# A change to a kernel

A Trainium2 kernel in Tile for eight cores. Each change is traced through the code before it is run; then its result is given, and at the end why.

## The inputs

From the reference program:

~~~python
kernel_name = 'mk_prb_d1_jaxref_r4_d640e3'
~~~

The reference program's inputs, by name, type and shape, before any split over the cores:

~~~text
L0_attn_hidden_states: bfloat16 [16, 512, 256]
L0_attn_up_w: bfloat16 [512, 256]
L0_attn_gate_w: bfloat16 [512, 256]
L0_attn_conv_w: bfloat16 [512, 4]
L0_attn_conv_b: bfloat16 [512]
L0_attn_q_w: bfloat16 [64, 512]
L0_attn_k_w: bfloat16 [64, 512]
L0_attn_g_w: bfloat16 [64, 512]
L0_attn_g_b: bfloat16 [64]
L0_attn_tau_w: bfloat16 [64, 512]
L0_attn_tau_b: bfloat16 [64]
L0_attn_ig_w1: bfloat16 [16, 512]
L0_attn_ig_w2: bfloat16 [512, 16]
L0_attn_ig_b2: bfloat16 [512]
L0_attn_residual_weight: bfloat16 [512]
L0_attn_norm_weight: bfloat16 [512]
L0_attn_down_w: bfloat16 [256, 512]
L0_ffn_w1_w: bfloat16 [1024, 256]
L0_ffn_w1_s: bfloat16 [1024]
L0_ffn_w2_w: bfloat16 [1024, 256]
L0_ffn_w2_s: bfloat16 [1024]
L0_ffn_h1_w: bfloat16 [1024, 1024]
L0_ffn_h1_s: bfloat16 [1024]
L0_ffn_h2_w: bfloat16 [1024, 1024]
L0_ffn_h2_s: bfloat16 [1024]
L0_ffn_w3_w: bfloat16 [256, 1024]
L0_ffn_w3_s: bfloat16 [256]
~~~

## The kernel

This version passes the check below. Lines that stand in the diff are not repeated here, as marked.

~~~python
import numpy as np
import ml_dtypes
from concourse import mybir
from concourse.bass import AP
BF = mybir.dt.bfloat16
F = mybir.dt.float32
U8 = mybir.dt.uint8
AF = mybir.ActivationFunctionType
OP = mybir.AluOpType
ALL8 = ("core_a", "core_b", "hbm")
def input_shard_spec():
    return {
        "L0_attn_hidden_states": (ALL8, None, None),
        "L0_ffn_w1_w": (ALL8, None),
        "L0_ffn_w2_w": (ALL8, None),
        "L0_ffn_h1_w": (ALL8, None),
        "L0_ffn_h2_w": (ALL8, None),
        "L0_ffn_w3_w": (None, ALL8),
    }
LEVELS_FINE = (16, 8, 4, 2, 1)
def _masks():
    m = np.zeros((128, 6, 32), np.uint8)
    j = np.arange(32)[:, None]
    i = np.arange(32)[None, :]
    for n, h in enumerate(LEVELS_FINE):
        ok = (j // (2 * h) == i // (2 * h)) & (j % (2 * h) < h) & (i % (2 * h) >= h)
        m[:, n, :] = np.tile(ok, (4, 1))
    m[:, 5, :] = np.tile(j == i, (4, 1))
    return m
def kernel(tc, ins, outs):
    nc = tc.nc
    V, G, S, T = nc.vector, nc.gpsimd, nc.scalar, nc.tensor
    A = lambda n: ins["L0_attn_" + n]
    W = lambda n: ins["L0_ffn_" + n]
    import contextlib
    with contextlib.ExitStack() as es:
        p = es.enter_context(tc.sbuf_pool(name="main", bufs=1))
        wk = es.enter_context(tc.sbuf_pool(name="work", bufs=2))
        pp = es.enter_context(tc.psum_pool(name="psum", bufs=1))
        def mm():
# ... lines 41 to 46 stand in the diff
        w12 = p.tile([128, 2, 256], BF, name="w12")
        upw = p.tile([128, 4, 256], BF, name="upw", tag="sh0")
        h1w = p.tile([128, 1024], BF, name="h1w", tag="sh1")
        qkgt = p.tile([128, 2, 512], BF, name="qkgt", tag="sh2")
        gatew = p.tile([128, 4, 256], BF, name="gatew", tag="sh3")
        ig1w = p.tile([16, 512], BF, name="ig1w")
        ig2w = p.tile([128, 4, 16], BF, name="ig2w")
        h2w = p.tile([128, 1024], BF, name="h2w", tag="sh4")
        w3w = p.tile([128, 2, 128], BF, name="w3w")
        downw = p.tile([128, 2, 512], BF, name="downw", tag="sh5")
        NV = 52
        vrow = p.tile([NV, 128], BF, name="vrow")
        cwb = p.tile([128, 4, 4], BF, name="cwb")
        msk = p.tile([128, 6, 32], U8, name="msk")
        off = {}
        r0 = 0
        vsrc = {}
        for nm, src, n in (("cb", A("conv_b"), 4), ("s1", W("w1_s"), 8), ("s2", W("w2_s"), 8), ("sh1", W("h1_s"), 8),
                           ("sh2", W("h2_s"), 8), ("s3", W("w3_s"), 2), ("igb", A("ig_b2"), 4),
                           ("rw", A("residual_weight"), 4), ("nw", A("norm_weight"), 4)):
            off[nm] = r0
            vsrc[nm] = (vrow[r0:r0 + n, :], src.rearrange("(t p) -> t p", p=128))
            r0 += n
        for nm in ("g_b", "tau_b"):
            off[nm] = r0
# ... lines 72 to 122 stand in the diff
        xn = p.tile([128, 8, 256], BF, name="xn", tag="sh8")
        xnT = p.tile([128, 2, 1024], BF, name="xnT")
        mA = p.tile([128, 4, 128], BF, name="mA")
        mB = p.tile([128, 8, 128], BF, name="mB", tag="sh6")
        mC = p.tile([128, 10, 128], BF, name="mC", tag="sh7")
# ... lines 128 to 133 stand in the diff
            for a in range(2):
                for c in range(4):
# ... lines 136 to 216 stand in the diff
                for kt in range(2):
                    T.matmul(ps[:], lhsT=eA[:, m, 2 * w + kt, :], rhs=xnT[:, kt, b * 512:b * 512 + 512], start=kt == 0, stop=kt == 1)
# ... lines 219 to 281 stand in the diff
                T.matmul(ps[:], lhsT=ig2T[:, t * 128:t * 128 + 128], rhs=zs[b][:], start=True, stop=True)
# ... lines 283 to 372 stand in the diff
                    sl = slice(64 * b, 64 * b + 64)
                    po = 32 * (n % 4)
                    T.matmul(ps[b][po:po + 32, o + (n // 4) * 32:o + (n // 4) * 32 + 32], lhsT=L[sl, n * 32:n * 32 + 32],
                             rhs=R[sl, n * 32:n * 32 + 32], start=True, stop=True, tile_position=(64 * b, po))
        def fine_out(ps, o, n):
# ... lines 378 to 458 stand in the diff
~~~

## The check

Each version is built for the chip and then run in the instruction-level simulator with its race detector on. The run must end, and the outputs must be finite and agree with the reference within bounds. A version can fail by a data race, a semaphore race, a deadlock, NaN or inf, wrong values, a read of memory that it has not written, or a refusal by the build. The simulator fills memory that was never written with NaN and refuses most reads of bytes that still belong to an earlier tile. Tile gives a tile its slot at its first write; tiles of one tag take their slots in the order in which the code first writes them, while other ready work may be reordered; a deadlock over slots is found when the kernel is built.

## Change 1, to the kernel above

~~~diff
--- before.py
+++ after.py
@@ -41,6 +41,8 @@
             return pp.tile([128, 512], F, tag="mm", bufs=6, name="mm")
         def tp(shape, dt):
             return pp.tile(shape, dt, tag="tp", bufs=2, name="tp")
+        EN = mybir.EngineType
+        es.enter_context(tc.manual_schedule(engines={EN.Activation, EN.DVE, EN.PE, EN.Pool, EN.SP}))
         ident = p.tile([128, 128], BF, name="ident")
         x_sb = p.tile([128, 8, 256], BF, name="x_sb")
         xv = A("hidden_states").rearrange("b (t p) d -> p b t d", p=128)
@@ -72,51 +74,56 @@
             for b in range(2):
                 vsrc[nm, b] = (vrow[r0:r0 + 1, 64 * b:64 * b + 64], A(nm).rearrange("(o k) -> o k", o=1))
             r0 += 1
-        Q = nc.sync.dma_start
+        col = lambda nm, i=0: vec[:, off[nm] + i:off[nm] + i + 1]
+        Q, Q2 = nc.sync.dma_start, nc.scalar.dma_start
         Q(out=x_sb[:, 0:4, :], in_=xv[:, 0])
-        Q(out=x_sb[:, 4:8, :], in_=xv[:, 1])
-        Q2 = nc.scalar.dma_start
         Q2(out=ident[:], in_=nc.inline_tensor(np.eye(128, dtype=ml_dtypes.bfloat16), name="identity_c")[:, :])
         Q(out=w12[:, 0], in_=W("w1_w")[:, :])
         Q2(out=w12[:, 1], in_=W("w2_w")[:, :])
         Q(out=upw[:], in_=A("up_w").rearrange("(t p) i -> p t i", p=128))
-        Q2(out=h1w[:], in_=W("h1_w")[:, :])
-        Q3 = nc.gpsimd.dma_start
-        Q3(out=cwb[:], in_=A("conv_w").rearrange("(t p) w -> p t w", p=128))
-        for q, k in ((Q, "cb"), (Q2, "s1"), (Q, "s2"), (Q2, "s3"), (Q, "sh1"), (Q2, "sh2"), (Q, "igb"), (Q2, "rw"), (Q, "nw"),
-                     (Q2, ("g_b", 0)), (Q2, ("g_b", 1)), (Q2, ("tau_b", 0)), (Q2, ("tau_b", 1))):
-            q(out=vsrc[k][0], in_=vsrc[k][1])
+        Q(out=x_sb[:, 4:8, :], in_=xv[:, 1])
         Q(out=gatew[:], in_=A("gate_w").rearrange("(t p) i -> p t i", p=128))
+        Q(out=h1w[:], in_=W("h1_w")[:, :])
+        Q(out=cwb[:], in_=A("conv_w").rearrange("(t p) w -> p t w", p=128))
+        for k in ("cb", "s1", "s2", "s3", "sh1", "sh2", "igb", "rw", "nw", ("g_b", 0), ("g_b", 1), ("tau_b", 0), ("tau_b", 1)):
+            Q(out=vsrc[k][0], in_=vsrc[k][1])
+        Q(out=h2w[:], in_=W("h2_w")[:, :])
+        Q(out=w3w[:], in_=W("w3_w").rearrange("(t p) c -> p t c", p=128))
         for n, nm in enumerate(("q_w", "k_w", "g_w", "tau_w")):
             Q(out=qkgt[64 * (n % 2):64 * (n % 2) + 64, n // 2, :], in_=A(nm)[:, :])
-        Q(out=h2w[:], in_=W("h2_w")[:, :])
-        Q(out=w3w[:], in_=W("w3_w").rearrange("(t p) c -> p t c", p=128))
         Q(out=ig1w[:], in_=A("ig_w1")[:, :])
         Q(out=ig2w[:], in_=A("ig_w2").rearrange("(t p) r -> p t r", p=128))
+        Q(out=downw[:], in_=A("down_w").rearrange("(t p) d -> p t d", p=128))
         Q(out=msk[:], in_=nc.inline_tensor(_masks(), name="level_masks_c")[:, :, :])
-        Q(out=downw[:], in_=A("down_w").rearrange("(t p) d -> p t d", p=128))
+        epsc = p.tile([128, 1], F, name="epsc")
+        V.memset(epsc[:], 1e-5)
+        warm = p.tile([128, 1], F, name="warm")
+        S.activation(warm[:], epsc[:], AF.Ln)
+        mhalf = p.tile([128, 8], F, name="mhalf")
+        V.memset(mhalf[:], -0.5)
+        lnc = p.tile([128, 1], F, name="lnc")
+        V.memset(lnc[:], float(8 * np.log(2.0)))
+        ones1 = p.tile([128, 2], BF, name="ones1")
+        V.memset(ones1[:], 1.0)
+        onesf = p.tile([128, 1], F, name="onesf")
+        V.memset(onesf[:], 1.0)
+        xT = p.tile([128, 4, 2, 516], BF, name="xT", tag="r2")
+        V.memset(xT[:, :, :, 0:4], 0.0)
         ones_bd = p.tile([128, 128], BF, name="ones_bd")
         V.memset(ones_bd[:], 0.0)
         V.memset(ones_bd[0:64, 0:64], 1.0)
         V.memset(ones_bd[64:128, 64:128], 1.0)
-        ones1 = p.tile([128, 2], BF, name="ones1")
-        V.memset(ones1[:], 1.0)
-        onesf = p.tile([128, 1], F, name="onesf")
-        V.memset(onesf[:], 1.0)
-        mhalf = p.tile([128, 8], F, name="mhalf")
-        V.memset(mhalf[:], -0.5)
-        lnc = p.tile([128, 1], F, name="lnc")
-        V.memset(lnc[:], float(8 * np.log(2.0)))
         igA = p.tile([128, 4, 32], BF, name="igA")
         V.memset(igA[:], 0.0)
         igB = p.tile([128, 4, 4, 32], BF, name="igB")
         V.memset(igB[:], 0.0)
-        xT = p.tile([128, 4, 2, 516], BF, name="xT", tag="r2")
-        V.memset(xT[:, :, :, 0:4], 0.0)
         fd = p.tile([128, 2, 4, 32], BF, name="fd")
-        V.memset(fd[:], 0.0)
         AT = p.tile([128, 2, 4, 512], BF, name="AT")
-        es.enter_context(tc.manual_schedule(engines={mybir.EngineType.Activation}))
+        G.memset(fd[:], 0.0)
+        for b in range(2):
+            base = AT[:, b, 0, 0:128]
+            (ps_, pn_), (is_, in_) = base.ap
+            G.memset(AP(base.tensor, base.offset, [(ps_, pn_), (640, 4), (is_, in_)]), 0.0)
         st = p.tile([128, 8, 6], F, name="st")
         mv = p.tile([128, 8, 2], F, name="mv")
         rstd = p.tile([128, 8], F, name="rstd")
@@ -128,6 +135,13 @@
         eA = p.tile([128, 8, 4, 128], BF, name="eA", tag="r1")
         eB = p.tile([128, 8, 8, 128], BF, name="eB", tag="r0")
         eC = p.tile([128, 8, 10, 128], BF, name="eC")
+        shT = p.tile([128, 4, 2, 512], BF, name="shT")
+        sg = p.tile([128, 4, 2, 512], BF, name="sg")
+        hA = p.tile([128, 8, 1024], BF, name="hA")
+        hB = p.tile([128, 8, 1024], BF, name="hB")
+        vec = p.tile([128, NV], F, name="vec")
+        cw = p.tile([128, 4, 4], F, name="cw")
+        gbh = p.tile([128, 5], F, name="gbh")
         def transposed(src, name, idx, eng):
             out = p.tile([128, 2, 512], BF, name=name)
             ps = tp([128, 2, 4, 128], BF)
@@ -136,81 +150,50 @@
                     T.transpose(ps[:, a, c, :], idx(src, a, c), ident[:])
             eng(out[:], ps[:].rearrange("p a c d -> p a (c d)"))
             return out
-        for b in range(2):
+        def stats(b):
             for t in range(4 * b, 4 * b + 4):
                 V.bn_stats(st[:, t, :], x_sb[:, t, :])
                 V.bn_aggr(mv[:, t, :], st[:, t, :])
             sl = slice(4 * b, 4 * b + 4)
-            V.tensor_scalar(rstd[:, sl], mv[:, sl, 1], 1e-5, None, op0=OP.add)
-            G.tensor_tensor(rstd[:, sl], rstd[:, sl], mhalf[:, 0:4], op=OP.pow)
+            S.activation(rstd[:, sl], mv[:, sl, 1], AF.Ln, bias=epsc[:, 0:1])
+            S.activation(rstd[:, sl], rstd[:, sl], AF.Exp, scale=-0.5)
+        def normed(b):
             for t in range(4 * b, 4 * b + 4):
                 V.tensor_scalar(xn[:, t, :], x_sb[:, t, :], mv[:, t, 0:1], rstd[:, t:t + 1], op0=OP.subtract, op1=OP.mult)
-            if b == 0:
-                ps = tp([128, 4, 128], BF)
-                for n in range(4):
-                    T.transpose(ps[:, n, :], w12[:, n // 2, (n % 2) * 128:(n % 2) * 128 + 128], ident[:])
-                S.copy(mA[:], ps[:])
-                upT = transposed(upw, "upT", lambda s, a, c: s[:, c, a * 128:a * 128 + 128], S.copy)
+        def xnT_of(b):
             ps = tp([128, 2, 4, 128], BF)
+            for t in range(4):
+                for kt in range(2):
+                    T.transpose(ps[:, kt, t, :], xn[:, 4 * b + t, kt * 128:kt * 128 + 128], ident[:])
+            S.copy(xnT[:, 0, 512 * b:512 * b + 512], ps[:, 0].rearrange("p t c -> p (t c)"))
+            V.tensor_copy(xnT[:, 1, 512 * b:512 * b + 512], ps[:, 1].rearrange("p t c -> p (t c)"))
+        def up(t, b, ev):
+            ps = mm()
             for kt in range(2):
-                for t in range(4):
-                    T.transpose(ps[:, kt, t, :], xn[:, 4 * b + t, kt * 128:kt * 128 + 128], ident[:])
-            S.copy(xnT[:, :, 512 * b:512 * b + 512], ps[:].rearrange("p k t c -> p k (t c)"))
-            if b == 0:
-                ps = tp([128, 8, 128], BF)
-                for n in range(8):
-                    T.transpose(ps[:, n, :], h1w[:, n * 128:n * 128 + 128], ident[:])
-                S.copy(mB[:], ps[:])
-        vec = p.tile([128, NV], F, name="vec")
-        ps = tp([128, NV], BF)
-        T.transpose(ps[:], vrow[:], ident[0:NV, 0:NV])
-        V.tensor_copy(vec[:], ps[:])
-        cw = p.tile([128, 4, 4], F, name="cw")
-        V.tensor_copy(cw[:], cwb[:])
-        col = lambda nm, i=0: vec[:, off[nm] + i:off[nm] + i + 1]
-        shT = p.tile([128, 4, 2, 512], BF, name="shT")
-        convs = []
-        for t in range(4):
-            for b in range(2):
-                ps = mm()
-                for kt in range(2):
-                    T.matmul(ps[:], lhsT=upT[:, kt, t * 128:t * 128 + 128], rhs=xnT[:, kt, b * 512:b * 512 + 512], start=kt == 0, stop=kt == 1)
-                S.copy(xT[:, t, b, 4:516], ps[:])
+                T.matmul(ps[:], lhsT=upT[:, kt, t * 128:t * 128 + 128], rhs=xnT[:, kt, b * 512:b * 512 + 512], start=kt == 0, stop=kt == 1)
+            ev(xT[:, t, b, 4:516], ps[:])
+        def gate(t, b):
+            ps = mm()
+            for kt in range(2):
+                T.matmul(ps[:], lhsT=gateT[:, kt, t * 128:t * 128 + 128], rhs=xnT[:, kt, b * 512:b * 512 + 512], start=kt == 0, stop=kt == 1)
+            S.activation(sg[:, t, b, :], ps[:], AF.Silu)
+        cvs = {}
+        def conv(t):
             E = G if t == 2 else V
-            c0 = wk.tile([128, 2, 512], BF, name="c0" if t != 2 else "c0p", bufs=2 if t != 2 else 1)
+            c0 = cvs[t] = wk.tile([128, 2, 512], BF, name=f"c0_{t}", bufs=1)
             c1 = wk.tile([128, 2, 512], BF, name="c1" if t != 2 else "c1p", bufs=1)
-            for j in range(4):
-                dst = c0 if j == 0 else c1
-                E.tensor_scalar(dst[:], xT[:, t, :, 1 + j:513 + j], cw[:, t, j:j + 1], None, op0=OP.mult)
-                if j:
-                    E.tensor_tensor(c0[:], c0[:], c1[:], op=OP.add)
-            convs.append(c0)
+            if t == 2:
+                E.tensor_scalar(c0[:], xT[:, t, :, 1:513], cw[:, t, 0:1], col("cb", t), op0=OP.mult, op1=OP.add)
+            else:
+                S.activation(c0[:], xT[:, t, :, 1:513], AF.Identity, bias=col("cb", t), scale=cw[:, t, 0:1])
+            yield
+            for j in range(1, 4):
+                E.tensor_scalar(c1[:], xT[:, t, :, 1 + j:513 + j], cw[:, t, j:j + 1], None, op0=OP.mult)
+                yield
+                E.tensor_tensor(c0[:], c0[:], c1[:], op=OP.add)
+                yield
         def conv_silu(t):
-            S.activation(shT[:, t], convs[t][:], AF.Silu, bias=col("cb", t))
-        with tc.collective(replica_groups=[list(range(8))], shared_outs=[eA[:], eB[:], eC[:]], sems=3) as cc:
-            for i, (sem, e, m) in enumerate(zip(cc.sems, (eA, eB, eC), (mA, mB, mC))):
-                if i == 2:
-                    ps = tp([128, 8, 128], BF)
-                    for n in range(8):
-                        T.transpose(ps[:, n, :], h2w[:, n * 128:n * 128 + 128], ident[:])
-                    V.tensor_copy(mC[:, 0:8], ps[:])
-                    for n in range(2):
-                        V.tensor_scalar(w3w[:, n, :], w3w[:, n, :], col("s3", n), None, op0=OP.mult)
-                    ps = tp([128, 2, 128], BF)
-                    for n in range(2):
-                        T.transpose(ps[:, n, :], w3w[:, n, :], ident[:])
-                    V.tensor_copy(mC[:, 8:10], ps[:])
-                n = cc.remote_dma_broadcast_einops(e[:], m[:], remote_sem=sem, repeat="R p f g -> S p R f g")
-                cc.wait_inc(sem, n, acquire=[e[:]])
-        gateT = transposed(gatew, "gateT", lambda s, a, c: s[:, c, a * 128:a * 128 + 128], V.tensor_copy)
-        sg = p.tile([128, 4, 2, 512], BF, name="sg")
-        def gate(t):
-            for b in range(2):
-                ps = mm()
-                for kt in range(2):
-                    T.matmul(ps[:], lhsT=gateT[:, kt, t * 128:t * 128 + 128], rhs=xnT[:, kt, b * 512:b * 512 + 512], start=kt == 0, stop=kt == 1)
-                S.activation(sg[:, t, b, :], ps[:], AF.Silu)
-        hA = p.tile([128, 8, 1024], BF, name="hA")
+            S.activation(shT[:, t], cvs[t][:], AF.Silu)
         def l1(b, m):
             pa, pb = mm(), mm()
             for w, ps in ((0, pa), (1, pb)):
@@ -219,63 +202,228 @@
             sil = wk.tile([128, 512], BF, name="sil", bufs=3)
             S.activation(sil[:], pa[:], AF.Silu, scale=col("s1", m))
             V.scalar_tensor_tensor(hA[:, m, b * 512:b * 512 + 512], pb[:], col("s2", m), sil[:], op0=OP.mult, op1=OP.mult)
-        gate(0)
-        conv_silu(0)
-        gate(1)
-        l1(0, 0)
-        l1(0, 1)
-        conv_silu(1)
-        gate(2)
-        l1(0, 2)
-        l1(0, 3)
-        conv_silu(3)
-        gate(3)
-        wT = transposed(qkgt, "wT", lambda s, a, c: s[:, a, c * 128:c * 128 + 128], V.tensor_copy)
-        for m in range(4, 8):
+        def take(gen, n):
+            for _ in range(n):
+                if next(gen, 0) == 0:
+                    return
+        with tc.collective(replica_groups=[list(range(8))], shared_outs=[eA[:], eB[:], eC[:]], sems=3) as cc:
+            def share(i, e, m):
+                n = cc.remote_dma_broadcast_einops(e[:], m[:], remote_sem=cc.sems[i], repeat="R p f g -> S p R f g")
+                cc.wait_inc(cc.sems[i], n, acquire=[e[:]])
+            ps = tp([128, 4, 128], BF)
+            for n in range(4):
+                T.transpose(ps[:, n, :], w12[:, n // 2, (n % 2) * 128:(n % 2) * 128 + 128], ident[:])
+            S.copy(mA[:], ps[:])
+            share(0, eA, mA)
+            stats(0)
+            normed(0)
+            upT = transposed(upw, "upT", lambda s, a, c: s[:, c, a * 128:a * 128 + 128], S.copy)
+            xnT_of(0)
+            ps = tp([128, 8, 128], BF)
+            for n in range(8):
+                T.transpose(ps[:, n, :], h1w[:, n * 128:n * 128 + 128], ident[:])
+            S.copy(mB[:], ps[:])
+            share(1, eB, mB)
+            stats(1)
+            normed(1)
+            for t in range(4):
+                up(t, 0, S.copy)
+            gateT = transposed(gatew, "gateT", lambda s, a, c: s[:, c, a * 128:a * 128 + 128], S.copy)
+            xnT_of(1)
+            ps = tp([128, NV], BF)
+            T.transpose(ps[:], vrow[:], ident[0:NV, 0:NV])
+            V.tensor_copy(vec[:], ps[:])
+            V.tensor_copy(cw[:], cwb[:])
+            c_ = {t: conv(t) for t in range(4)}
+            up(2, 1, V.tensor_copy)
+            take(c_[2], 7)
+            up(0, 1, V.tensor_copy)
+            take(c_[0], 3)
+            up(1, 1, S.copy)
+            up(3, 1, S.copy)
+            gate(0, 0)
+            gate(1, 0)
+            take(c_[0], 2)
+            ps = tp([128, 8, 128], BF)
+            for n in range(8):
+                T.transpose(ps[:, n, :], h2w[:, n * 128:n * 128 + 128], ident[:])
+            S.copy(mC[:, 0:8], ps[:])
+            take(c_[0], 2)
+            take(c_[1], 1)
+            for n in range(2):
+                V.tensor_scalar(w3w[:, n, :], w3w[:, n, :], col("s3", n), None, op0=OP.mult)
+            gate(2, 0)
+            gate(3, 0)
+            ps = tp([128, 2, 128], BF)
+            for n in range(2):
+                T.transpose(ps[:, n, :], w3w[:, n, :], ident[:])
+            S.copy(mC[:, 8:10], ps[:])
+            take(c_[1], 2)
+            conv_silu(0)
+            share(2, eC, mC)
+        for t in range(4):
+            gate(t, 1)
+        take(c_[1], 1)
+        for m in range(8):
             l1(0, m)
-        conv_silu(2)
-        gbh = p.tile([128, 5], F, name="gbh")
+            if m < 4:
+                take(c_[1], 1)
+            if m == 3:
+                conv_silu(1)
+                take(c_[3], 1)
+            if m > 3:
+                take(c_[3], 1)
+            if m == 5:
+                wT = transposed(qkgt, "wT", lambda s, a, c: s[:, a, c * 128:c * 128 + 128], S.copy)
         V.tensor_scalar(gbh[:, 0:1], col("tau_b"), 0.5, None, op0=OP.mult)
         V.tensor_scalar(gbh[:, 1:5], vec[:, off["igb"]:off["igb"] + 4], 0.5, None, op0=OP.mult)
-        pg = {}
-        for n in (2, 3, 1, 0):
+        for m in range(8):
+            l1(1, m)
+            if m < 2:
+                take(c_[3], 1)
+            if m == 2:
+                conv_silu(3)
+            if m == 5:
+                conv_silu(2)
+            if m == 3:
+                V.tensor_copy(igB[:, :, :, 0:16], ig2w[:].unsqueeze(2).to_broadcast([128, 4, 4, 16]))
+                ps = tp([128, 4, 16], BF)
+                for c in range(4):
+                    T.transpose(ps[:, c, :], ig1w[:, c * 128:c * 128 + 128], ident[0:16, 0:16])
+                V.tensor_copy(igA[:, :, 0:16], ps[:])
+            if m == 6:
+                ig2T = p.tile([128, 512], BF, name="ig2T")
+                ps = tp([128, 4, 128], BF)
+                for c in range(4):
+                    T.transpose(ps[:, c, :], igB[:, c].rearrange("p g r -> p (g r)"), ident[:])
+                S.copy(ig2T[:], ps[:].rearrange("p c d -> p (c d)"))
+        hC = hA
+        outb = p.tile([128, 8, 256], BF, name="outb", tag="sh8")
+        acc = p.tile([128, 8, 256], F, name="acc")
+        queue = []
+        def hidden_group(src, dst, e, snm, m, t0, t1):
+            def mms():
+                ps = mm()
+                for k in range(8):
+                    T.matmul(ps[:, 0:t1 - t0], lhsT=e[:, m, k, :], rhs=src[:, k, t0:t1], start=k == 0, stop=k == 7)
+                return ps
+            return mms, lambda ps: S.activation(dst[:, m, t0:t1], ps[:, 0:t1 - t0], AF.Gelu, scale=col(snm, m))
+        def final_group(tt):
+            def mms():
+                ps = mm()
+                for k in range(8):
+                    T.matmul(ps[:, 0:256], lhsT=hC[:, k, tt * 128:tt * 128 + 128], rhs=eC[:, k, 8:10, :].rearrange("p a c -> p (a c)"), start=k == 0, stop=k == 7)
+                return ps
+            return mms, lambda ps: V.tensor_add(outb[:, tt, :], ps[:, 0:256], acc[:, tt, :])
+        for b in range(2):
+            queue += [hidden_group(hA, hB, eB, "sh1", m, 512 * b, 512 * b + 512) for m in range(8)]
+        queue += [hidden_group(hB, hC, eC, "sh2", m, 0, 512) for m in range(8)]
+        held = []
+        def ffn(n=1, hold=False):
+            for _ in range(min(n, len(queue))):
+                mms, ev = queue.pop(0)
+                ps = mms()
+                held.append((ev, ps))
+            if not hold:
+                release()
+        def release():
+            while held:
+                ev, ps = held.pop(0)
+                ev(ps)
+        tau = p.tile([128, 512], F, name="tau", tag="sh0")
+        u = p.tile([128, 512], F, name="u", tag="sh1")
+        g = p.tile([128, 512], F, name="g", tag="sh3")
+        lg = p.tile([128, 512], F, name="lg", tag="sh6")
+        gt = p.tile([128, 512], F, name="gt", tag="sh4")
+        c = p.tile([128, 512], F, name="c", tag="sh2")
+        kf = p.tile([128, 512], F, name="kf", tag="sh7")
+        nn = p.tile([128, 512], F, name="nn")
+        ksq = p.tile([128, 512], BF, name="ksq")
+        qs = p.tile([128, 512], BF, name="qs")
+        kn = p.tile([128, 512], BF, name="kn")
+        def proj(n):
             ps = mm()
-            for kt in range(4):
+            for kt in (0, 1, 3, 2):
                 for b in range(2):
                     T.matmul(ps[64 * b:64 * b + 64, :], lhsT=wT[:, n // 2, kt * 128 + (n % 2) * 64:kt * 128 + (n % 2) * 64 + 64],
-                             rhs=shT[:, kt, b, :], start=kt == 0, stop=kt == 3)
-            pg[n] = ps
-        tau = p.tile([128, 512], F, name="tau", tag="sh0")
-        u = p.tile([128, 512], F, name="u", tag="sh1")
-        V.tensor_scalar(u[:], pg[2][:], col("g_b"), None, op0=OP.add)
-        S.activation(tau[:], pg[3][:], AF.Tanh, bias=gbh[:, 0:1], scale=0.5)
+                             rhs=shT[:, kt, b, :], start=kt == 0, stop=kt == 2)
+            return ps
+        pt = proj(3)
+        S.activation(tau[:], pt[:], AF.Tanh, bias=gbh[:, 0:1], scale=0.5)
+        pg = proj(2)
+        V.tensor_scalar(u[:], pg[:], col("g_b"), None, op0=OP.add)
         V.tensor_scalar(tau[:], tau[:], 0.5, 0.5, op0=OP.mult, op1=OP.add)
-        ksq = p.tile([128, 512], BF, name="ksq")
-        S.square(ksq[:], pg[1][:])
-        kf = p.tile([128, 512], F, name="kf", tag="sh2")
-        V.tensor_copy(kf[:], pg[1][:])
-        qs = p.tile([128, 512], BF, name="qs")
-        V.tensor_scalar(qs[:], pg[0][:], 0.5 * 64 ** -0.5, None, op0=OP.mult)
-        ps = tp([128, 4, 16], BF)
-        for c in range(4):
-            T.transpose(ps[:, c, :], ig1w[:, c * 128:c * 128 + 128], ident[0:16, 0:16])
-        V.tensor_copy(igA[:, :, 0:16], ps[:])
-        V.tensor_copy(igB[:, :, :, 0:16], ig2w[:].unsqueeze(2).to_broadcast([128, 4, 4, 16]))
-        ig2T = p.tile([128, 512], BF, name="ig2T")
-        ps = tp([128, 4, 128], BF)
-        for c in range(4):
-            T.transpose(ps[:, c, :], igB[:, c].rearrange("p g r -> p (g r)"), ident[:])
-        V.tensor_copy(ig2T[:], ps[:].rearrange("p c d -> p (c d)"))
+        S.activation(g[:], pg[:], AF.Softplus, bias=col("g_b"))
+        pk = proj(1)
+        S.square(ksq[:], pk[:])
+        V.tensor_copy(kf[:], pk[:])
+        pq = proj(0)
+        V.tensor_scalar(lg[:], g[:], 2.0 ** -63, None, op0=OP.max)
+        V.tensor_mul(gt[:], g[:], tau[:])
+        V.tensor_scalar(qs[:], pq[:], 0.5 * 64 ** -0.5, None, op0=OP.mult)
+        S.activation(lg[:], lg[:], AF.Ln)
+        V.tensor_tensor_scan(c[:], onesf[:].to_broadcast([128, 512]), gt[:], 0.0, op0=OP.mult, op1=OP.add)
+        pn = tp([128, 512], F)
+        T.matmul(pn[:], lhsT=ones_bd[:], rhs=ksq[:], start=True, stop=True)
+        ffn(6, hold=True)
+        V.tensor_scalar(nn[:], pn[:], 1e-24, None, op0=OP.max)
+        S.activation(nn[:], nn[:], AF.Ln, scale=65536.0)
+        nref = p.tile([128, 3], F, name="nref")
+        cr = c[:].rearrange("p (n w) -> p n w", w=128)
+        V.tensor_scalar(nref[:], cr[:, 0:3, 127], -1.0, None, op0=OP.mult)
+        FINE = (64, 32, 16, 8, 4, 2, 1)
+        X = {}
+        xt_ = p.tile([128, 2, 512], BF, name="x_big")
+        X[256], X[128] = xt_[:, 0], xt_[:, 1]
+        dd, dpair, xpair = {}, {}, {}
+        for i in range(0, 7, 2):
+            n = min(2, 7 - i)
+            dt_ = wk.tile([128, n, 512], mybir.dt.float16, name=f"d{i}", tag=f"c0_{i // 2}", bufs=1)
+            xt_ = p.tile([128, n, 512], BF, name=f"x{i}", **({"tag": ("upT", None, "gateT", None, "wT")[i]} if i < 6 else {}))
+            for k in range(n):
+                dd[FINE[i + k]], X[FINE[i + k]] = dt_[:, k], xt_[:, k]
+            dpair[i], xpair[i] = dt_, xt_
+        def split(a, h):
+            return a.rearrange("p (n two h) -> p n two h", two=2, h=h)
+        def diff(h, E):
+            cv, dv = split(c[:], h), split(dd[h], h)
+            ref = cv[:, :, 0, h - 1:h].to_broadcast([128, 256 // h, h])
+            E.tensor_tensor(dv[:, :, 0, :], cv[:, :, 0, :], ref, op=OP.subtract)
+            E.tensor_tensor(dv[:, :, 1, :], ref, cv[:, :, 1, :], op=OP.subtract)
+        for h in (4, 2, 1, 8):
+            diff(h, G)
+        for h in (64, 32, 16):
+            diff(h, V)
+        V.tensor_tensor(lg[:], lg[:], u[:], op=OP.min)
+        V.tensor_mul(lg[:], lg[:], tau[:])
+        V.scalar_tensor_tensor(lg[:], nn[:], -0.5, lg[:], op0=OP.mult, op1=OP.add)
+        pos = lambda h, n, r: (X[h][:, 2 * h * n:2 * h * n + h], X[h][:, 2 * h * n + h:2 * h * n + 2 * h], nref[:, r:r + 1], cr[:, r, 127:128])
+        for h, n, r in ((256, 0, 1), (128, 0, 0), (128, 1, 2)):
+            k_, q_, nr, rf = pos(h, n, r)
+            o = 2 * h * n
+            S.activation(k_, c[:, o:o + h], AF.Exp, bias=nr)
+            S.activation(q_, c[:, o + h:o + 2 * h], AF.Exp, bias=rf, scale=-1.0)
+        S.activation(xpair[0][:], dpair[0][:], AF.Exp)
+        S.activation(lg[:], lg[:], AF.Exp, bias=lnc[:, 0:1])
+        V.tensor_mul(kn[:], kf[:], lg[:])
+        S.activation(X[16], dd[16], AF.Exp)
+        S.activation(xpair[4][:], dpair[4][:], AF.Exp)
+        S.activation(xpair[6][:], dpair[6][:], AF.Exp)
+        S.activation(X[8], dd[8], AF.Exp)
+        def scale_x(h):
+            xv_ = split(X[h], h)
+            V.tensor_mul(xv_[:, :, 0, :], xv_[:, :, 0, :], split(kn[:], h)[:, :, 0, :])
+            V.tensor_mul(xv_[:, :, 1, :], xv_[:, :, 1, :], split(qs[:], h)[:, :, 1, :])
         vtok = p.tile([128, 8, 512], BF, name="vtok")
+        vT = p.tile([128, 4, 2, 512], BF, name="vT", tag="vx")
         zs = []
-        for b in range(2):
+        def z_of(b):
             ps = tp([128, 512], F)
-            for g in range(4):
-                T.matmul(ps[32 * g:32 * g + 32, :], lhsT=igA[:, g, :], rhs=xT[:, g, b, 4:516], start=True, stop=True, tile_position=(0, 32 * g))
+            for g_ in range(4):
+                T.matmul(ps[32 * g_:32 * g_ + 32, :], lhsT=igA[:, g_, :], rhs=xT[:, g_, b, 4:516], start=True, stop=True, tile_position=(0, 32 * g_))
             z = wk.tile([128, 512], BF, name="z")
             V.tensor_copy(z[:], ps[:])
             zs.append(z)
-        vT = p.tile([128, 4, 2, 512], BF, name="vT", tag="vx")
         def value(t):
             for b in range(2):
                 ps = mm()
@@ -283,90 +431,37 @@
                 S.activation(vT[:, t, b, :], ps[:], AF.Tanh, bias=gbh[:, 1 + t:2 + t], scale=0.5)
             V.tensor_scalar(vT[:, t], vT[:, t], 1.0, None, op0=OP.add)
             V.tensor_mul(vT[:, t], vT[:, t], xT[:, t, :, 4:516])
-        for m in range(8):
-            l1(1, m)
-            if m % 2:
-                value(m // 2)
-        V.memset(AT[:], 0.0)
-        for b in range(2):
-            for tt in range(0, 4, 2):
-                ps = tp([128, 2, 4, 128], BF)
-                for d in range(2):
-                    for t in range(4):
-                        T.transpose(ps[:, d, t, :], vT[:, t, b, (tt + d) * 128:(tt + d) * 128 + 128], ident[:])
-                V.tensor_copy(vtok[:, 4 * b + tt:4 * b + tt + 2, :], ps[:].rearrange("p d t c -> p d (t c)"))
-        downT = p.tile([128, 4, 256], BF, name="downT")
-        ps = tp([128, 4, 2, 128], BF)
-        for c in range(4):
-            for hh in range(2):
-                T.transpose(ps[:, c, hh, :], downw[:, hh, c * 128:c * 128 + 128], ident[:])
-        for c in range(4):
-            V.tensor_scalar(downT[:, c, :], ps[:, c].rearrange("p h d -> p (h d)"), col("nw", c), None, op0=OP.mult)
-        g = p.tile([128, 512], F, name="g", tag="sh3")
-        S.activation(g[:], u[:], AF.Softplus)
-        gt = p.tile([128, 512], F, name="gt", tag="sh4")
-        V.tensor_mul(gt[:], g[:], tau[:])
-        c = p.tile([128, 512], F, name="c", tag="sh5")
-        V.tensor_tensor_scan(c[:], onesf[:].to_broadcast([128, 512]), gt[:], 0.0, op0=OP.mult, op1=OP.add)
-        lg = p.tile([128, 512], F, name="lg", tag="sh6")
-        V.tensor_scalar(lg[:], g[:], 2.0 ** -63, None, op0=OP.max)
-        S.activation(lg[:], lg[:], AF.Ln)
-        V.tensor_tensor(lg[:], lg[:], u[:], op=OP.min)
-        V.tensor_mul(lg[:], lg[:], tau[:])
-        ps = tp([128, 512], F)
-        T.matmul(ps[:], lhsT=ones_bd[:], rhs=ksq[:], start=True, stop=True)
-        nn = p.tile([128, 512], F, name="nn", tag="sh7")
-        V.tensor_scalar(nn[:], ps[:], 1e-24, None, op0=OP.max)
-        S.activation(nn[:], nn[:], AF.Ln, scale=65536.0)
-        V.scalar_tensor_tensor(lg[:], nn[:], -0.5, lg[:], op0=OP.mult, op1=OP.add)
-        S.activation(lg[:], lg[:], AF.Exp, bias=lnc[:, 0:1])
-        kn = p.tile([128, 512], BF, name="kn")
-        V.tensor_mul(kn[:], kf[:], lg[:])
-        def level(h):
-            X = wk.tile([128, 512], BF, name="X", bufs=3)
-            d = wk.tile([128, 512], F, name="d", bufs=2)
-            n = 256 // h
-            r4 = lambda a: a.rearrange("p (n two h) -> p n two h", two=2, h=h)
-            cv, dv, xv_ = r4(c[:]), r4(d[:]), r4(X[:])
-            ref = cv[:, :, 0, h - 1:h].to_broadcast([128, n, h])
-            V.tensor_sub(dv[:, :, 0, :], cv[:, :, 0, :], ref)
-            V.tensor_sub(dv[:, :, 1, :], ref, cv[:, :, 1, :])
-            S.activation(X[:], d[:], AF.Exp)
-            V.tensor_mul(xv_[:, :, 0, :], xv_[:, :, 0, :], r4(kn[:])[:, :, 0, :])
-            V.tensor_mul(xv_[:, :, 1, :], xv_[:, :, 1, :], r4(qs[:])[:, :, 1, :])
-            return X
+        def vtok_of(b, tt):
+            ps = tp([128, 2, 4, 128], BF)
+            for d in range(2):
+                for t in range(4):
+                    T.transpose(ps[:, d, t, :], vT[:, t, b, (tt + d) * 128:(tt + d) * 128 + 128], ident[:])
+            V.tensor_copy(vtok[:, 4 * b + tt:4 * b + tt + 2, :], ps[:].rearrange("p d t c -> p d (t c)"))
         def lv():
             return [tp([128, 512], F) for _ in range(2)]
-        X = level(256)
-        ps = lv()
-        for J in range(2):
+        def score256():
+            ps = lv()
+            x_ = X[256]
+            for J in range(2):
+                for b in range(2):
+                    T.matmul(ps[b][:, J * 256:J * 256 + 256], lhsT=x_[64 * b:64 * b + 64, J * 128:J * 128 + 128], rhs=x_[64 * b:64 * b + 64, 256:512], start=True, stop=True)
             for b in range(2):
-                T.matmul(ps[b][:, J * 256:J * 256 + 256], lhsT=X[64 * b:64 * b + 64, J * 128:J * 128 + 128], rhs=X[64 * b:64 * b + 64, 256:512], start=True, stop=True)
-        for b in range(2):
-            V.tensor_copy(AT[:, b, 0:2, 256:512], ps[b][:].rearrange("p (j i) -> p j i", j=2))
-        X = level(128)
-        ps = lv()
-        for n in range(2):
+                V.tensor_copy(AT[:, b, 0:2, 256:512], ps[b][:].rearrange("p (j i) -> p j i", j=2))
+        def score128():
+            ps = lv()
+            x_ = X[128]
+            for n in range(2):
+                for b in range(2):
+                    T.matmul(ps[b][:, n * 128:n * 128 + 128], lhsT=x_[64 * b:64 * b + 64, n * 256:n * 256 + 128],
+                             rhs=x_[64 * b:64 * b + 64, n * 256 + 128:n * 256 + 256], start=True, stop=True)
             for b in range(2):
-                T.matmul(ps[b][:, n * 128:n * 128 + 128], lhsT=X[64 * b:64 * b + 64, n * 256:n * 256 + 128],
-                         rhs=X[64 * b:64 * b + 64, n * 256 + 128:n * 256 + 256], start=True, stop=True)
-        for b in range(2):
-            base = AT[:, b, 0, 128:256]
-            (ps_, pn), (is_, in_) = base.ap
-            V.tensor_copy(AP(base.tensor, base.offset, [(ps_, pn), (1280, 2), (is_, in_)]), ps[b][:, 0:256].rearrange("p (j i) -> p j i", j=2))
-        ps = lv()
-        X = level(64)
-        for n in range(4):
-            for b in range(2):
-                sl = slice(64 * b, 64 * b + 64)
-                T.matmul(ps[b][0:64, n * 64:n * 64 + 64], lhsT=X[sl, n * 128:n * 128 + 64], rhs=X[sl, n * 128 + 64:n * 128 + 128], start=True, stop=True)
-        X = level(32)
-        for n in range(8):
-            for b in range(2):
-                sl = slice(64 * b, 64 * b + 64)
-                po = 64 * (n % 2)
-                T.matmul(ps[b][po:po + 32, 256 + (n // 2) * 32:256 + (n // 2) * 32 + 32], lhsT=X[sl, n * 64:n * 64 + 32],
-                         rhs=X[sl, n * 64 + 32:n * 64 + 64], start=True, stop=True, tile_position=(64 * b, po))
+                base = AT[:, b, 0, 128:256]
+                (ps_, pn_), (is_, in_) = base.ap
+                V.tensor_copy(AP(base.tensor, base.offset, [(ps_, pn_), (1280, 2), (is_, in_)]), ps[b][:, 0:256].rearrange("p (j i) -> p j i", j=2))
+        def dview(p0, p1, c0, w, b):
+            base = AT[p0:p1, b, 0, c0:c0 + w]
+            (ps_, pn_), (is_, in_) = base.ap
+            return AP(base.tensor, base.offset, [(ps_, pn_), (640, 4), (is_, in_)])
         def fine(ps, o, L, R):
             for n in range(16):
                 for b in range(2):
@@ -378,81 +473,134 @@
             for b in range(2):
                 V.copy_predicated(fd[:, b], msk[:, n:n + 1, :].to_broadcast([128, 4, 32]),
                                   ps[b][:, o:o + 128].rearrange("p (j i) -> p j i", j=4))
-        X = level(16)
-        fine(ps, 384, X, X)
-        def dview(p0, p1, c0, w, b):
-            base = AT[p0:p1, b, 0, c0:c0 + w]
-            (ps_, pn), (is_, in_) = base.ap
-            return AP(base.tensor, base.offset, [(ps_, pn), (640, 4), (is_, in_)])
-        for b in range(2):
-            V.tensor_copy(dview(0, 64, 64, 64, b), ps[b][0:64, 0:256].rearrange("p (j i) -> p j i", j=4))
-            for gq in range(2):
-                V.tensor_copy(dview(64 * gq, 64 * gq + 32, 64 * gq + 32, 32, b), ps[b][64 * gq:64 * gq + 32, 256:384].rearrange("p (j i) -> p j i", j=4))
-        fine_out(ps, 384, 0)
-        ps = lv()
-        for n, h in enumerate((8, 4, 2, 1)):
-            X = level(h)
-            fine(ps, 128 * n, X, X)
-            fine_out(ps, 128 * n, n + 1)
-        ps = lv()
-        fine(ps, 0, kn, qs)
-        fine_out(ps, 0, 5)
-        for gq in range(4):
+        def score_mid():
+            ps = lv()
+            for n in range(4):
+                for b in range(2):
+                    sl = slice(64 * b, 64 * b + 64)
+                    T.matmul(ps[b][0:64, n * 64:n * 64 + 64], lhsT=X[64][sl, n * 128:n * 128 + 64], rhs=X[64][sl, n * 128 + 64:n * 128 + 128], start=True, stop=True)
+            for n in range(8):
+                for b in range(2):
+                    sl = slice(64 * b, 64 * b + 64)
+                    po = 64 * (n % 2)
+                    T.matmul(ps[b][po:po + 32, 256 + (n // 2) * 32:256 + (n // 2) * 32 + 32], lhsT=X[32][sl, n * 64:n * 64 + 32],
+                             rhs=X[32][sl, n * 64 + 32:n * 64 + 64], start=True, stop=True, tile_position=(64 * b, po))
+            fine(ps, 384, X[16], X[16])
             for b in range(2):
-                V.tensor_copy(dview(32 * gq, 32 * gq + 32, 32 * gq, 32, b), fd[32 * gq:32 * gq + 32, b])
+                V.tensor_copy(dview(0, 64, 64, 64, b), ps[b][0:64, 0:256].rearrange("p (j i) -> p j i", j=4))
+                for gq in range(2):
+                    V.tensor_copy(dview(64 * gq, 64 * gq + 32, 64 * gq + 32, 32, b), ps[b][64 * gq:64 * gq + 32, 256:384].rearrange("p (j i) -> p j i", j=4))
+            fine_out(ps, 384, 0)
+        def score_fine():
+            ps = lv()
+            for n, h in enumerate((8, 4, 2, 1)):
+                fine(ps, 128 * n, X[h], X[h])
+            for n in range(4):
+                fine_out(ps, 128 * n, n + 1)
+        def score_diag():
+            ps = lv()
+            fine(ps, 0, kn, qs)
+            fine_out(ps, 0, 5)
+            for gq in range(4):
+                for b in range(2):
+                    V.tensor_copy(dview(32 * gq, 32 * gq + 32, 32 * gq, 32, b), fd[32 * gq:32 * gq + 32, b])
         xg = p.tile([128, 4, 2, 512], BF, name="xg", tag="vx")
-        acc = p.tile([128, 8, 256], F, name="acc")
         rms = p.tile([128, 8], F, name="rms")
-        xsqs = []
-        for b in range(2):
-            for t in range(4):
-                ps = mm()
-                for J in range(4):
-                    T.matmul(ps[:, J * 128:512], lhsT=vtok[:, 4 * b + J, t * 128:t * 128 + 128], rhs=AT[:, b, J, J * 128:512], start=J == 0, stop=J == 3)
-                og = wk.tile([128, 512], BF, name="og")
-                V.scalar_tensor_tensor(og[:], shT[:, t, b, :], col("rw", t), ps[:], op0=OP.mult, op1=OP.add)
-                V.tensor_mul(xg[:, t, b, :], og[:], sg[:, t, b, :])
-                xsq = wk.tile([128, 512], BF, name=f"xsq{t}", bufs=1)
-                V.tensor_mul(xsq[:], xg[:, t, b, :], xg[:, t, b, :])
-                xsqs.append(xsq)
+        downT = p.tile([128, 4, 256], BF, name="downT")
+        xsqs = {}
+        def down_weights():
+            ps = tp([128, 4, 2, 128], BF)
+            for c_i in range(4):
+                for hh in range(2):
+                    T.transpose(ps[:, c_i, hh, :], downw[:, hh, c_i * 128:c_i * 128 + 128], ident[:])
+            for c_i in range(4):
+                V.tensor_scalar(downT[:, c_i, :], ps[:, c_i].rearrange("p h d -> p (h d)"), col("nw", c_i), None, op0=OP.mult)
+        def attend(b, t):
+            ps = mm()
+            for J in range(4):
+                T.matmul(ps[:, J * 128:512], lhsT=vtok[:, 4 * b + J, t * 128:t * 128 + 128], rhs=AT[:, b, J, J * 128:512], start=J == 0, stop=J == 3)
+            og = wk.tile([128, 512], BF, name="og")
+            V.scalar_tensor_tensor(og[:], shT[:, t, b, :], col("rw", t), ps[:], op0=OP.mult, op1=OP.add)
+            V.tensor_mul(xg[:, t, b, :], og[:], sg[:, t, b, :])
+            xsqs[b, t] = wk.tile([128, 512], BF, name=f"xsq{t}", bufs=1)
+            V.tensor_mul(xsqs[b, t][:], xg[:, t, b, :], xg[:, t, b, :])
+        def rms_of(b):
             ps = tp([128, 4], F)
             for tt in range(4):
                 for t in range(4):
-                    T.matmul(ps[:, tt:tt + 1], lhsT=xsqs[4 * b + t][:, tt * 128:tt * 128 + 128], rhs=ones1[:, 0:1], start=t == 0, stop=t == 3)
+                    T.matmul(ps[:, tt:tt + 1], lhsT=xsqs[b, t][:, tt * 128:tt * 128 + 128], rhs=ones1[:, 0:1], start=t == 0, stop=t == 3)
             sl = slice(4 * b, 4 * b + 4)
             V.tensor_scalar(rms[:, sl], ps[:], 1.0 / 512, 1e-5, op0=OP.mult, op1=OP.add)
             G.tensor_tensor(rms[:, sl], rms[:, sl], mhalf[:, 0:4], op=OP.pow)
+        def down(b, tt):
+            ps = tp([128, 256], F)
+            for t in range(4):
+                T.matmul(ps[:], lhsT=xg[:, t, b, tt * 128:tt * 128 + 128], rhs=downT[:, t, :], start=t == 0, stop=t == 3)
+            i = 4 * b + tt
+            V.scalar_tensor_tensor(acc[:, i, :], ps[:], rms[:, i:i + 1], x_sb[:, i, :], op0=OP.mult, op1=OP.add)
+        scale_x(256)
+        scale_x(128)
+        z_of(0)
+        z_of(1)
+        release()
+        score256()
+        for h in (64, 32, 16):
+            scale_x(h)
+        ffn()
+        score128()
+        value(0)
+        ffn()
+        score_mid()
+        for h in (8, 4, 2, 1):
+            scale_x(h)
+        value(1)
+        ffn()
+        score_fine()
+        value(2)
+        ffn()
+        score_diag()
+        value(3)
+        down_weights()
+        ffn()
+        for b in range(2):
+            for tt in (0, 2):
+                vtok_of(b, tt)
+            ffn()
+        for b in range(2):
+            attend(b, 0)
+            attend(b, 1)
+            ffn()
+            attend(b, 2)
+            attend(b, 3)
+            ffn()
+            ffn()
+            rms_of(b)
+            ffn()
             for tt in range(4):
-                ps = tp([128, 256], F)
-                for t in range(4):
-                    T.matmul(ps[:], lhsT=xg[:, t, b, tt * 128:tt * 128 + 128], rhs=downT[:, t, :], start=t == 0, stop=t == 3)
-                V.scalar_tensor_tensor(acc[:, 4 * b + tt, :], ps[:], rms[:, 4 * b + tt:4 * b + tt + 1], x_sb[:, 4 * b + tt, :], op0=OP.mult, op1=OP.add)
-        hB = p.tile([128, 8, 1024], BF, name="hB")
-        outb = p.tile([128, 8, 256], BF, name="outb", tag="sh8")
+                down(b, tt)
+            ffn()
+        ffn(24)
         gath = [p.tile([128, 8, n, 256], BF, name=f"gath{i}", tag=f"r{i}") for i, n in enumerate((4, 2, 2))]
         ov = outs[0].rearrange("(r b) (t p) d -> p r b t d", p=128, b=2)
-        def hidden(src, dst, e, snm, b):
-            for m in range(8):
-                ps = mm()
-                for k in range(8):
-                    T.matmul(ps[:], lhsT=e[:, m, k, :], rhs=src[:, k, b * 512:b * 512 + 512], start=k == 0, stop=k == 7)
-                S.activation(dst[:, m, b * 512:b * 512 + 512], ps[:], AF.Gelu, scale=col(snm, m))
-        hC = hA
-        def final(b):
-            for tt in range(4 * b, 4 * b + 4):
-                ps = mm()
-                for k in range(8):
-                    T.matmul(ps[:, 0:256], lhsT=hC[:, k, tt * 128:tt * 128 + 128], rhs=eC[:, k, 8:10, :].rearrange("p a c -> p (a c)"), start=k == 0, stop=k == 7)
-                V.tensor_add(outb[:, tt, :], ps[:, 0:256], acc[:, tt, :])
-        for b in range(2):
-            hidden(hA, hB, eB, "sh1", b)
-        hidden(hB, hC, eC, "sh2", 0)
-        final(0)
-        hidden(hB, hC, eC, "sh2", 1)
-        final(1)
-        with tc.collective(replica_groups=[list(range(8))], shared_outs=[g_[:] for g_ in gath], sems=3) as cc:
-            for i, (t0, t1) in enumerate(((0, 4), (4, 6), (6, 8))):
-                n = cc.remote_dma_broadcast_einops(gath[i][:], outb[:, t0:t1, :], remote_sem=cc.sems[i], repeat="R p f g -> S p R f g")
-                cc.wait_inc(cc.sems[i], n, acquire=[gath[i][:]])
+        h2 = [hidden_group(hB, hC, eC, "sh2", m, 512 + 256 * h, 768 + 256 * h) for h in range(2) for m in range(8)]
+        fin = [final_group(tt) for tt in range(8)]
+        with tc.collective(replica_groups=[list(range(8))], shared_outs=[g_[:] for g_ in gath], sems=4) as cc:
+            def send(i, dst, t0, t1):
+                n = cc.remote_dma_broadcast_einops(dst, outb[:, t0:t1, :], remote_sem=cc.sems[i], repeat="R p f g -> S p R f g")
+                cc.wait_inc(cc.sems[i], n, acquire=[dst])
                 for tt in range(t0, t1):
-                    nc.sync.dma_start(out=ov[:, :, tt // 4, tt % 4, :], in_=gath[i][:, :, tt - t0, :])
+                    nc.sync.dma_start(out=ov[:, :, tt // 4, tt % 4, :], in_=dst[:, :, tt - t0, :])
+            def run(groups):
+                for mms, ev in groups:
+                    ev(mms())
+            run(h2[0:1])
+            run(fin[0:4])
+            send(0, gath[0][:], 0, 4)
+            run(h2[1:9])
+            run(fin[4:6])
+            send(1, gath[1][:], 4, 6)
+            run(h2[9:16])
+            run(fin[6:7])
+            send(2, gath[2][:, :, 0:1, :], 6, 7)
+            run(fin[7:8])
+            send(3, gath[2][:, :, 1:2, :], 7, 8)
~~~

### Trace

1. The diff in order.
- Hunk 1: `tc.manual_schedule` opens before the first instruction, over ACT, DVE, PE, Pool and SP.
- Hunk 2: DMAs are reordered and most go to SP; `epsc` and `warm` are new; `fd` and only the diagonal blocks of `AT` are zeroed on Pool.
- Hunks 3-4: tiles are hoisted; `rstd` becomes Ln then Exp on ACT; `conv` is a generator with tags `c0_0`..`c0_3`; the first collective encloses the front end.
- Hunk 5: the l1 loops, an FFN queue with a hold, reordered projections, the `x*` and `d*` tiles, and new homes for `c`, `kf` and `nn`.
- Hunks 6-7: score functions, an interleaved tail, and a second collective with four sends and `sems=4`.

2. Does SBUF still fit? Bytes per partition, `main`:
- `w12` 1024, `sh0`..`sh5` 6 x 2048, `ig1w` 1024, `ig2w` 128, `w3w` 512, `vrow` 256, `cwb` 32, `msk` 192: 15456.
- `x_sb` 4096, `ident` 256, `sh8` 4096, `xnT` 4096, `mA` 1024, `sh6` 2048, `sh7` 2560: running 33632.
- `r1` 8192, `r0` 16384, `eC` 20480, `r2` 8256: 86944.
- `shT`, `sg` 16384; `hA`, `hB` 32768; `AT` 8192; `fd`, `igA`, `igB`, `ig2T` 2816: 147104.
- `upT`, `gateT`, `wT` 6144; `vtok`, `vx` 16384; `downT` 2048; `acc` 8192: 179872.
- `nn` 2048; `ksq`, `qs`, `kn` 3072; `x_big` 2048; `x6` 1024: 188064. Small tiles padded to 32 bytes: 1120, giving 189184.
- `work`: `c0_*` 8192, `c1` and `c1p` 4096, `sil` 3072, `z` 2048, `og` 2048, `xsq*` 4096: 23552.

The total is 212736. The Trainium skill's SBUF page gives about 208 KiB usable. By the same count the earlier kernel holds 212640, so growth is 96 bytes and about 100 remain. It fits, narrowly.

3. Are all conv steps emitted before each `conv_silu`? A generator yields 1 + 3 x 2 = 7 times. Conv 2 takes 7 at once. Conv 0 takes 3 + 2 + 2 = 7 before `conv_silu(0)`. Conv 1 takes 1 + 2 + 1 and one in each of m = 0..3, 8 in all; the last returns the default 0. `conv_silu(1)` follows at m = 3. Conv 3 takes 1 at m = 3, 4 for m = 4..7, then 2: 7, before `conv_silu(3)` at m = 2. The shared single `c1` slot is first written at j = 1, after the previous user's last add. `vec` and `cw` are copied before any generator runs, and each `up(t, 0)` and `up(t, 1)` precedes its conv. The first access reads columns 1:513, whose 1..3 come from the `xT` memset. Closed.

4. Can the held FFN groups deadlock the six mm banks? `ffn(6, hold=True)` takes all six. The projection tiles before it are read by earlier lines, the last being `V.tensor_scalar(qs[:], pq[:], ...)`. Between the hold and `release()` only `tp` tiles are written: `z_of(0)` and `z_of(1)`, after `pn` is consumed into `nn`. The next `mm()` is in the `ffn()` after `score256`, past `release()`. No cycle.

5. Would `ffn(24)` hold too many? The queue has 8 x 2 + 8 = 24 groups. Six are held first. Single calls: one after `scale_x(16)`, then after `value(0)`, `value(1)`, `value(2)` and `down_weights`, making 5; two in the vtok loop; five in each of two attention trips. That is 17, so 23 are gone and `min(n, len(queue))` is 1. No seven-deep hold arises.

6. Is `hC = hA` overwritten too early? Groups 0..15 read `hA` for both halves before group 16 writes `hA[:, 0, 0:512]`. The later `h2` groups write columns from 512 up, also after group 15. `fin[0:4]` reads 0:512, complete after group 23. `fin[4:6]` reads 512:768, complete after `h2[0:8]`. `fin[6:8]` follows `h2[15]`. Closed.

7. `AT` is no longer fully zeroed: does `attend` read unwritten bytes? It reads `AT[:, b, J, J * 128:512]`. The memset step 640 = 512 + 128 covers the diagonal block of each J. `score256` writes J = 0, 1 columns 256:512. `score128` writes J = 0 columns 128:256 and, at step 1280 = 2 x 512 + 256, J = 2 columns 384:512. J = 0 has 0:128, 128:256, 256:512; J = 1 has 128:256, 256:512; J = 2 has 256:384, 384:512; J = 3 has 384:512. Everything read is written.

8. Tag reuse. `x0`, `x2`, `x4` take the slots of `upT`, `gateT`, `wT`, each 2048 bytes, last read by `up(3, 1)`, `gate(3, 1)` and `proj(0)`, all earlier. `d0`..`d6` reuse `c0_0`..`c0_3`, the last reader being `conv_silu(2)` at l1(1, 5). `c` follows `qkgt`, read by the `wT` transposes. `kf` follows `mC`; its wait is on the send, which precedes it. `xg` follows `vT` after all `vtok_of` calls. `xsq*` of b = 0 is read by `rms_of(0)` before b = 1 writes. `gath` follows `eB`, `eA` and `xT`, all finished after `ffn(24)`. Since every predecessor's last reader is earlier in program order, the five in-order streams form no slot cycle.

9. The numbers. With order `(0, 1, 3, 2)`, `start` is on the first and `stop` on the last product. The two b groups write partitions 0-63 and 64-127; the Trainium skill's PSUM page clears bits per quadrant, so neither start harms the other. The references for h = 256 and 128 are positions 255, 127 and 383, which are `cr` indices 1, 0 and 2 at column 127, matching `pos`. The `d` tiles become fp16, but every difference is non-positive because `c` is a sum of positive terms; large magnitudes, where rounding is coarse, have tiny exponentials. Ln with `epsc`, then Exp at -0.5, is the same reciprocal root. Adding `cb` first in conv and Softplus with bias `g_b` are algebraically the former values.

10. Operand legality. Pool touches only SBUF in `conv(2)`, `diff`, the memsets and pow. No DVE instruction reads two PSUM tensors. ACT's bias and scale in conv are `[128, 1]` fp32 columns.

11. The collectives. The first sends `mA`, `mB`, `mC` after their copies, on separate semaphores, and each `e` is acquired before its first use. A Pool wait inside it can only delay the convs: all eight cores issue share 0 without needing anything that share delivers. The second uses `cc.sems[0..3]`, one per send; sends 2 and 3 fill disjoint slices `0:1` and `1:2` of `gath[2]`, and each output DMA reads only the slice its own `wait_inc` acquired. The sent `outb` ranges 0:4, 4:6, 6:7 and 7:8 are written before their sends, and `acc` is complete. How the builder orders these waits under the wider manual schedule is not printed.

12. No fault survived. The riskiest new accesses are the partly zeroed `AT`, closed by the writers in step 7, and the six-bank hold, closed by `release()` before the next `mm()`. Remaining doubt lies in the about 100 spare bytes and in the collective's behaviour under manual scheduling. The forecast is a pass.

Verdict before the run: it passes the check (chance of passing: 77 in 100).

### Result

The version passed the check.

## Why change 1 passed

A near version read memory that it had not written, or went out of bounds:

~~~text
concourse.bass_interp.WorkerFailure: Worker process crashed during simulation: 1 (exit code 1), 2 (exit code 1), 3 (exit code 1), 4 (exit code 1), 5 (exit code 1), 6 (exit code 1), 7 (exit code 1), 8 (exit code 1)
Worker 1 raised RuntimeError: Attempt to read data for sbuf tensor AT_175 (id: 32) accessed memory that's partially uninitialized
(The other workers' errors are in this exception's `raised`, and on stderr.)
~~~

From that version to this one:

~~~diff
--- before.py
+++ after.py
@@ -121,5 +121,8 @@
         AT = p.tile([128, 2, 4, 512], BF, name="AT")
         G.memset(fd[:], 0.0)
-        G.memset(AT[:, :, 0, :], 0.0)
+        for b in range(2):
+            base = AT[:, b, 0, 0:128]
+            (ps_, pn_), (is_, in_) = base.ap
+            G.memset(AP(base.tensor, base.offset, [(ps_, pn_), (640, 4), (is_, in_)]), 0.0)
         st = p.tile([128, 8, 6], F, name="st")
         mv = p.tile([128, 8, 2], F, name="mv")
~~~

The easiest place to break is the partly cleared `AT`. The old kernel cleared all of it with `V.memset(AT[:], 0.0)`. This one clears only four 128-column diagonal blocks per `b`, while `attend` reads `AT[:, b, J, J * 128:512]`.

`score256` and `score128` fill every off-diagonal block in that range. Inside a diagonal block, the `dview` copies write only blocks on or above the diagonal. For J = 1, partitions 32:64 at columns 128:160 have no writer except the memset. Its pattern `(640, 4)` steps 512 + 128 elements, so it starts at columns 0, 128, 256 and 384 of J = 0 to 3. Its last element is 1920 + 127 = 2047, the end of that `b`.

The near version cleared `AT[:, :, 0, :]`, that is J = 0 only, and was refused as "partially uninitialized" on `AT_175`. The message names no reader; likely it is the `attend` matmul at J = 1, as `attend` holds the only reads of `AT`. The deciding rule, from the check and that message, is that every byte a matmul reads must have been written. The matmul reads the below-diagonal blocks too, so they need real zeros. What a chip would do with either version is not run.

The trace in hindsight. Step 7 decided it: its list of writers for J = 0 to 3 recounts correctly, including 1280 = 2 x 512 + 256, and the near version's message confirms that the diagonal memset carries the weight.

Step 11 is false in "A Pool wait inside it can only delay the convs" if that wait is meant to be the one of `cc.wait_inc`. By default `cc.wait_inc` executes nothing and holds no engine; this core's later accesses to the acquired buffers wait. Neither collective passes `block_collective`, so `cc.wait_inc` itself adds no Pool wait. Step 1 also misplaces one item: the new first collective opens in hunk 5, while hunks 3-4 only remove the old one.

The other counts hold: 212736 bytes with about 100 spare, 23 of 24 groups gone before `ffn(24)`, and 7 yields per conv. The pass settles both open doubts of step 12 for this build and simulator: the space fits, and the collectives work under the wider manual schedule. Step 11 left the builder's ordering as not printed.

To carry over. When a whole-tile memset is narrowed to a strided one, list for each block the later matmul reads who writes it, and check the stride reaches every block whose remaining writers cover only a triangle.
